# A change to a kernel

A Trainium2 kernel in raw Bass. Each change is traced through the code before it is run; then its result is given, and at the end why.

## The inputs

From the reference program:

~~~python
kernel_name = 'mk_recurrent_d2_jaxref_r8_6437e5'
~~~

The reference program's inputs, by name, type and shape:

~~~text
L0_attn_hidden_states: float32 [4, 1024, 256]
L0_attn_Wq: float32 [256, 256]
L0_attn_bq: float32 [256]
L0_attn_Wk: float32 [128, 256]
L0_attn_bk: float32 [128]
L0_attn_Wv: float32 [128, 256]
L0_attn_bv: float32 [128]
L0_attn_Wo: float32 [256, 256]
L0_attn_bo: float32 [256]
L0_attn_rand_matrix: float32 [8, 16]
L0_ffn_wg: float32 [8, 256]
L0_ffn_w1: float32 [8, 256, 352]
L0_ffn_w2: float32 [8, 176, 256]
L1_attn_Wq: float32 [256, 256]
L1_attn_bq: float32 [256]
L1_attn_Wk: float32 [256, 256]
L1_attn_bk: float32 [256]
L1_attn_Wv: float32 [256, 256]
L1_attn_bv: float32 [256]
L1_attn_Wo: float32 [256, 256]
L1_attn_bo: float32 [256]
L1_ffn_gate_w: float32 [16, 256]
L1_ffn_expert_gate_up: float32 [16, 352, 256]
L1_ffn_expert_down: float32 [16, 256, 176]
L1_ffn_shared_gate_up: float32 [1408, 256]
L1_ffn_shared_down: float32 [256, 704]
L1_ffn_shared_gate_vec: float32 [1, 256]
~~~

## The kernel

This version passes the check below. Parts that the changes do not touch are left out, as marked.

~~~python
from contextlib import ExitStack, contextmanager
import concourse.bass as bass
from concourse import mybir
F32 = mybir.dt.float32
F32R = mybir.dt.float32r
BF16 = mybir.dt.bfloat16
ALU = mybir.AluOpType
ACT = mybir.ActivationFunctionType
AX = mybir.AxisListType
P = 128
BATCH, SEQ, HID = 4, 1024, 256
TOKENS = BATCH * SEQ
TILES = TOKENS // P
KT = HID // P
CHUNK = 512
CHUNKS = TOKENS // CHUNK
TPC = CHUNK // P
HEADS, D = 16, 16
KV_HEADS = 8
QK_HEADS = HEADS + KV_HEADS
SHARE = -2.0 * (HEADS // KV_HEADS) / D
RF = D // 2
POS_TILES = SEQ // P
EPS = 1e-5
NEG = -1e30
ROUND = 1.5 * 2.0 ** 23
TWO_PI = 6.283185005187988
MID = 176
E0, TOP0 = 8, 2
E1, TOP1 = 16, 4
RW1 = E1 + 2
SHARED = 704
MIDS = -(-SHARED // P)
HALF = MID // 2
# ... lines 35 to 41 stand in the diff
QK_TILES = 2 * HID // P
STACK = 4 * D
ROWS = STACK + 2
ROUNDS = GROUPS * BATCH
PADDED = 96
SPAN = SEQ // CHUNK
@contextmanager
def phase(nc, shared=None):
    if shared is not None:
        yield shared
        return
# ... lines 53 to 56 left out
def new_semaphore(nc, ctx, name):
# ... lines 58 to 60 left out
class Steps:
    def __init__(self, eng, sem):
        self.eng, self.sem, self.n, self.base = eng, sem, 0, 0
    def link(self, ins):
        self.n += 1
        ins.then_inc(self.sem, 1)
        self.eng.wait_ge(self.sem, self.base + self.n)
def three_passes(pe, out, w_hi, w_lo, x_hi, x_lo, kt, first=True, last=True, check=False):
    n = 0
    for k in range(kt):
        for w, x in ((w_hi, x_hi), (w_hi, x_lo), (w_lo, x_hi)):
            ins = pe.matmul(out, w(k), x(k), start=first and n == 0, stop=last and n == 3 * kt - 1,
                            skip_group_check=check)
            n += 1
    return ins
def tile_statistics(nc, ctx, tag, x_sb, mean_rstd):
    stats = ctx.enter_context(nc.sbuf_tensor(f"{tag}_stats", [P, 2, 6], F32))
    stats_step, aggr_step = new_semaphore(nc, ctx, f"{tag}_stats_step"), new_semaphore(nc, ctx, f"{tag}_aggr_step")
    def count(dve, t):
        dve.bn_stats(stats[:, t % 2, :], x_sb[:, t, :]).then_inc(stats_step, 1)
        dve.wait_ge(stats_step, t + 1)
        dve.bn_aggr(mean_rstd[:, t, :], stats[:, t % 2, :]).then_inc(aggr_step, 1)
    return count, aggr_step
def standardise(nc, tag, mean_rstd, statistics, load=None, shared=None):
    LOADS = TILES // 4
    with phase(nc, shared) as (ctx, block):
        def sem(name):
            return new_semaphore(nc, ctx, f"{tag}_{name}")
# ... lines 89 to 97 left out
        def _(dve):
# ... lines 99 to 102 left out
            dve.wait_ge(aggr_step, TILES)
# ... lines 104 to 106 left out
            dve.reciprocal(mean_rstd[:, :, 1], mean_rstd[:, :, 1]).then_inc(mr_done, 1)
            dve.wait_ge(mr_done, 1)
        @block.scalar
        def _(act):
            act.wait_ge(stats_done, 1)
            act.activation(mean_rstd[:, :, 1], mean_rstd[:, :, 1], ACT.Sqrt).then_inc(root_done, 1)
def split_weights(nc, tag, pairs, loads, scale=(), shared=None):
    with phase(nc, shared) as (ctx, block):
        w_in = new_semaphore(nc, ctx, f"{tag}_w_in")
        hi_done = new_semaphore(nc, ctx, f"{tag}_hi_done")
        lo_done = new_semaphore(nc, ctx, f"{tag}_lo_done")
        scaled = new_semaphore(nc, ctx, f"{tag}_scaled")
        @block.sync
        def _(sp):
            for dst, src in loads:
                sp.dma_start(dst, src).then_inc(w_in, 16)
        @block.vector
        def _(dve):
            dve.wait_ge(w_in, 16 * len(loads))
            for dst, src, factor in scale:
                dve.tensor_scalar(dst, src, factor, None, ALU.mult).then_inc(scaled, 1)
            if scale:
                dve.wait_ge(scaled, len(scale))
            for raw, hi, lo in pairs:
                dve.tensor_copy(hi, raw).then_inc(hi_done, 1)
            for n, (raw, hi, lo) in enumerate(pairs):
                dve.wait_ge(hi_done, n + 1)
                dve.tensor_tensor(lo, raw, hi.bitcast(F32), ALU.subtract).then_inc(lo_done, 1)
            if pairs:
                dve.wait_ge(lo_done, len(pairs))
def in_steps(eng, *stages, tiles=TILES, first=None):
    most = max(lag for lag, _ in stages)
    first = first or POS_TILES
    assert most <= first and first % POS_TILES == 0
    def step(n):
        for lag, stage in stages:
            if lag <= n < tiles + lag:
                stage(n - lag, (n - lag) % POS_TILES, (n - lag) // POS_TILES)
    for n in range(first):
        step(n)
    whole = tiles // POS_TILES
    with eng.Fori(first // POS_TILES, whole) as b:
        for i in range(POS_TILES):
            for lag, stage in stages:
                back = -(-(lag - i) // POS_TILES) if lag > i else 0
                stage(b * POS_TILES + (i - lag), (i - lag) % POS_TILES, b - back if back else b)
    for n in range(whole * POS_TILES, tiles + most):
        step(n)
def late(t, n):
# ... lines 156 to 162 stand in the diff
        def sem(name):
            return new_semaphore(nc, ctx, f"fa_{name}")
        def sb(name, shape, dt=F32):
            return ctx.enter_context(nc.sbuf_tensor(f"fa_{name}", shape, dt))
        def ps(name, shape, n):
            return [ctx.enter_context(nc.psum_tensor(f"fa_{name}{i}", shape, F32)) for i in range(n)]
        BATCHED = 4
        xn = sb("xn", [P, 2, HID])
        st_hi, st_lo = sb("st_hi", [P, 2, HID], F32R), sb("st_lo", [P, 2, HID], F32R)
        qk, rot_a, rot_b, rot, sq, rotT = (sb(x, [P, 2, NQK]) for x in ("qk", "rot_a", "rot_b", "rot", "sq", "rotT"))
        v = sb("v", [P, TILES, KV_HEADS * D])
        n2, inv = sb("n2", [P, POS_TILES, QK_HEADS]), sb("inv", [P, POS_TILES, QK_HEADS])
        p_sb = sb("p_sb", [P, POS_TILES, QK_HEADS, RF])
# ... lines 176 to 205 stand in the diff
        @block.vector
        def _(dve):
            def normalise(t, i, b):
                if late(t, 2):
                    dve.wait_ge(xT_done, t - 1)
                    dve.wait_ge(kept[i % 2], (t - i % 2) * 8)
                dve.tensor_scalar(xn[:, i % 2, :], tile_of(x_sb, t), mean_rstd[:, bass.ds(t, 1), 0],
                                  mean_rstd[:, bass.ds(t, 1), 1], ALU.subtract, ALU.mult).then_inc(xn_done, 1)
            def low_half(t, i, b):
                dve.wait_ge(hi_done, t + 1)
                dve.tensor_tensor(st_lo[:, i % 2, :], psT[i % 2][:, 0:HID], st_hi[:, i % 2, :].bitcast(F32), ALU.subtract)\
                   .then_inc(lo_done, 1)
            def square_norm(t, i, b):
                dve.wait_ge(sq_done, t + 1)
                dve.tensor_reduce(n2[:, i, :], sq[:, i % 2, :].rearrange("p (h d) -> p h d", d=D), AX.X, ALU.add)\
                   .then_inc(n2_done, 1)
            def bounded_norm(t, i, b):
# ... lines 223 to 226 left out
            def inverse_norm(t, i, b):
# ... lines 228 to 231 left out
            def in_turns(t, i, b):
# ... lines 233 to 239 left out
            def whole_turns(t, i, b):
# ... lines 241 to 243 left out
            def fraction(t, i, b):
                dve.wait_ge(turns_part, t * 2 + 2)
                a = turns[:, i % 2, :, :]
                dve.tensor_tensor(a, a, whole[:, i % 2, :, :], ALU.subtract).then_inc(turns_done, 1)
            def differences(t, i, b):
# ... lines 249 to 253 left out
                dve.tensor_tensor(apart[:, i % 2, :, :, :], q4, k4, ALU.subtract).then_inc(apart_done, 1)
            def sine_sums(t, i, b):
                dve.wait_ge(sines_done, t + 1)
                if late(t, 2):
                    dve.wait_ge(weighed_done, t - 1)
                dve.tensor_reduce(A[:, i % 2, :, :], apart[:, i % 2, :, :, :], AX.X, ALU.add).then_inc(A_done, 1)
            def centre(t, i, b):
                dve.wait_ge(A_done, t + 1)
                dve.tensor_scalar(A[:, i % 2, :, :], A[:, i % 2, :, :], RF / 2.0, None, ALU.subtract).then_inc(centred, 1)
            def weigh(t, i, b):
                dve.wait_ge(centred, t + 1)
                dve.wait_ge(v_out, t + 1)
                if late(t, 2):
                    dve.wait_ge(sums_done, t - 1)
# ... lines 268 to 294 stand in the diff
                    act.wait_ge(p_done, t - 1)
                act.activation(rotT[:, i % 2, :], psR[:, 0:NQK], ACT.Copy).then_inc(rotT_out, 1)
            def keep_p(t, i, b):
                act.wait_ge(p_done, t + 1)
                if late(t, POS_TILES):
                    act.wait_ge(turns_done, t - (POS_TILES - 1))
                act.activation(p_sb[:, i, :, :].rearrange("p h f -> p (h f)"), psP[:, 0:QK_HEADS * RF], ACT.Copy).then_inc(p_out, 1)
            def norm(t, i, b):
                if i % BATCHED == BATCHED - 1:
                    some = slice(i - BATCHED + 1, i + 1)
                    act.wait_ge(n2_done, t + 1)
                    if late(t, POS_TILES):
                        act.wait_ge(turns_done, t - (POS_TILES - 1))
                    act.activation(inv[:, some, :], n2[:, some, :], ACT.Sqrt).then_inc(norm_done, BATCHED)
            def sines(t, i, b):
                s = apart[:, i % 2, :, :, :]
                act.wait_ge(apart_done, t + 1)
                act.activation(s, s, ACT.Sin, scale=TWO_PI / 2).then_inc(sine_done, 1)
            def squares(t, i, b):
                s = apart[:, i % 2, :, :, :]
                act.wait_ge(sine_done, t + 1)
                act.activation(s, s, ACT.Square).then_inc(sines_done, 1)
            def take_out(t, i, b):
                act.wait_ge(sums_done, t + 1)
# ... lines 319 to 330 stand in the diff
                pool.wait_ge(qk_out, t + 1)
                if late(t, 2):
                    pool.wait_ge(rotT_done, t - 1)
                q3, a3, b3 = (x[:, i % 2, :].rearrange("p (h d) -> p h d", d=D) for x in (qk, rot_a, rot_b))
                cos_i = cos[:, i, :].unsqueeze(1).broadcast_to([P, QK_HEADS, D])
                pool.tensor_tensor(a3, q3, cos_i, ALU.mult).then_inc(rot_parts, 1)
                for half in range(2):
                    sin_i = sin[:, i, half * RF:half * RF + RF].unsqueeze(1).broadcast_to([P, QK_HEADS, RF])
                    other = (1 - half) * RF
                    pool.tensor_tensor(b3[:, :, half * RF:half * RF + RF], q3[:, :, other:other + RF], sin_i, ALU.mult)\
                        .then_inc(rot_parts, 1)
                pool.wait_ge(rot_parts, t * 3 + 3)
                pool.tensor_tensor(rot[:, i % 2, :], rot_a[:, i % 2, :], rot_b[:, i % 2, :], ALU.add).then_inc(rot_done, 1)
            pool.memset(ones[:].bitcast(F32), 1.0).then_inc(ones_done, 1)
            pool.memset(blank[:, :], 0.0).then_inc(ones_done, 1)
            in_steps(pool, (1, rotate), first=16)
        @block.tensor
        def _(pe):
            def transpose(t, i, b):
                pe.wait_ge(xn_done, t + 1)
                if late(t, 2):
                    pe.wait_ge(lo_done, t - 1)
                for k in range(KT):
                    ins = pe.transpose(psT[i % 2][:, k * P:(k + 1) * P], xn[:, i % 2, k * P:(k + 1) * P], ident[:])
# ... lines 355 to 370 stand in the diff
                    pe.wait_ge(rotT_out, t)
                for k in range(NQK // P):
                    ins = pe.transpose(psR[:, k * P:(k + 1) * P], rot[:, i % 2, k * P:(k + 1) * P], ident[:])
                ins.then_inc(rotT_done, 1)
            def random_projection(t, i, b):
                pe.wait_ge(rotT_out, t + 1)
                if late(t, 1):
                    pe.wait_ge(p_out, t)
                for k in range(NQK // P):
# ... lines 380 to 385 stand in the diff
                if late(t, 1):
                    pe.wait_ge(out_done, t)
# ... lines 388 to 394 stand in the diff
    assert BUFS == TPC == QK_TILES
    NV = HID + RW1
    with phase(nc, shared) as (ctx, block):
        def sem(name):
            return new_semaphore(nc, ctx, f"ps_{name}")
        def sb(name, shape, dt=F32):
            return ctx.enter_context(nc.sbuf_tensor(f"ps_{name}", shape, dt))
        def ps(name, shape, n):
            return [ctx.enter_context(nc.psum_tensor(f"ps_{name}{i}", shape, F32)) for i in range(n)]
        xn = sb("xn", [P, 2, HID])
        st_hi, st_lo = sb("st_hi", [P, BUFS, HID], F32R), sb("st_lo", [P, BUFS, HID], F32R)
        v_st = sb("v_st", [P, BUFS, HEADS, STRIP])
        qk_hi, qk_lo = sb("qk_hi", [P, BUFS, CHUNK], F32R), sb("qk_lo", [P, BUFS, CHUNK], F32R)
        psT, psV, psK = ps("psT", [P, HID], 2), ps("psV", [P, CHUNK], 2), ps("psK", [P, CHUNK], BUFS)
        xn_done, xT_done, hi_done, lo_done, kept, v_done, v_out, logits_out, pads_done, qk_done, qkhi_out, qklo_out = (
            sem(x) for x in ("xn_done", "xT_done", "hi_done", "lo_done", "kept", "v_done", "v_out", "logits_out", "pads_done",
# ... lines 411 to 416 left out
        def _(dve):
            def normalise(t, i, b):
                if late(t, 2):
                    dve.wait_ge(xT_done, t - 1)
                    dve.wait_ge(rows_kept[i % 2], (t - i % 2) * 8)
                dve.tensor_scalar(xn[:, i % 2, :], tile_of(x_sb, t), mean_rstd[:, bass.ds(t, 1), 0],
                                  mean_rstd[:, bass.ds(t, 1), 1], ALU.subtract, ALU.mult).then_inc(xn_done, 1)
            def low_half(t, i, b):
                dve.wait_ge(hi_done, t + 1)
                if late(t, BUFS):
                    dve.wait_ge(kept, (t - BUFS) * 2 + 2)
                    dve.wait_ge(v_done, t - (BUFS - 1))
                dve.tensor_tensor(st_lo[:, i % BUFS, :], psT[i % 2][:], st_hi[:, i % BUFS, :].bitcast(F32), ALU.subtract)\
                   .then_inc(lo_done, 1)
            def values(t, i, b):
                dve.wait_ge(v_done, t + 1)
                if late(t, BUFS):
                    dve.wait_ge(v_stored[i % BUFS], (t - i % BUFS) * 4)
                dve.tensor_tensor(v_st[:, i % BUFS, :, 0:D], psV[i % 2][:, 0:HID].rearrange("p (h d) -> p h d", d=D),
                                  bias_v[:].rearrange("p (h d) -> p h d", d=D), ALU.add).then_inc(v_out, 1)
            def qk_low_half(k, i, b):
# ... lines 438 to 441 left out
                dve.scalar_tensor_tensor(qk_lo[:, m, :], psK[m][:], bias_qk[:, m:m + 1], qk_hi[:, m, :].bitcast(F32),
                                         ALU.add, ALU.subtract).then_inc(qklo_out, 1)
# ... lines 444 to 446 left out
        def _(act):
            def high_half(t, i, b):
                act.wait_ge(xT_done, t + 1)
                if late(t, BUFS):
                    act.wait_ge(kept, (t - BUFS) * 2 + 2)
                    act.wait_ge(v_done, t - (BUFS - 1))
                act.activation(st_hi[:, i % BUFS, :], psT[i % 2][:], ACT.Copy).then_inc(hi_done, 1)
            def keep_logits(t, i, b):
                act.wait_ge(v_out, t + 1)
                act.activation(tile_of(logits, t), psV[i % 2][:, HID:NV], ACT.Copy).then_inc(logits_out, 1)
            def qk_high_half(k, i, b):
                m = i % BUFS
                act.wait_ge(qk_done, k + 1)
                if late(k, BUFS):
                    act.wait_ge(qk_stored[m], (k - m) * 8)
                act.activation(qk_hi[:, m, :], psK[m][:], ACT.Identity, bias=bias_qk[:, m:m + 1]).then_inc(qkhi_out, 1)
            def save(t, i, b):
# ... lines 464 to 466 left out
                for half, XT in enumerate((XT_hi, XT_lo)):
                    act.dma_start(xt_dram[half].rearrange("(b s) p k n -> b s p k n", s=SPAN)[bass.ds(b, 1), i // TPC]
                                  .rearrange("a p k n -> p (a k) n"), XT[:, :, bass.ds(t * P, CHUNK)].bitcast(F32)).then_inc(saved, 16)
# ... lines 470 to 472 left out
        def _(pool):
            for b in range(BUFS):
                pool.memset(v_st[:, b, :, D:D + 1], 1.0).then_inc(pads_done, 1)
                pool.memset(v_st[:, b, :, D + 1:STRIP], 0.0).then_inc(pads_done, 1)
            def keep(t, i, b):
# ... lines 478 to 483 left out
        def _(pe):
            def transpose(t, i, b):
                pe.wait_ge(xn_done, t + 1)
                if late(t, 2):
                    pe.wait_ge(lo_done, t - 1)
                for k in range(KT):
                    ins = pe.transpose(psT[i % 2][:, k * P:(k + 1) * P], xn[:, i % 2, k * P:(k + 1) * P], ident[:])
                ins.then_inc(xT_done, 1)
            def values_and_logits(t, i, b):
                pe.wait_ge(lo_done, t + 1)
                if late(t, 2):
                    pe.wait_ge(logits_out, t - 1)
                three_passes(pe, psV[i % 2][:, 0:NV], lambda k: st_hi[:, i % BUFS, k * P:(k + 1) * P],
                             lambda k: st_lo[:, i % BUFS, k * P:(k + 1) * P], lambda k: w_vr[0][:, k, :],
                             lambda k: w_vr[1][:, k, :], KT).then_inc(v_done, 1)
            def features(k, i, b):
# ... lines 500 to 505 left out
                three_passes(pe, psK[m][:], lambda j: w_qk[0][:, j, m * P:(m + 1) * P],
                             lambda j: w_qk[1][:, j, m * P:(m + 1) * P], lambda j: XT_hi[:, j, chunk],
                             lambda j: XT_lo[:, j, chunk], KT).then_inc(qk_done, 1)
            in_steps(pe, (0, transpose), (1, values_and_logits), (QK_LAG, features))
        @block.sync
        def _(sp):
            def store_v(t, i, b):
                sp.wait_ge(v_out, t + 1)
# ... lines 514 to 517 left out
            def store_qk(k, i, b):
                m = i % BUFS
                side, rows = m // KT, bass.ds(m % KT * P, P)
                first = i // TPC * CHUNK
                sp.wait_ge(qklo_out, k + 1)
                for half, st in enumerate((qk_hi, qk_lo)):
                    dst = qk_dram[half, side].rearrange("(b g) r n -> b (g r) n", g=GROUPS)[bass.ds(b, 1), rows, first:first + CHUNK]
                    sp.dma_start(dst.rearrange("a r n -> r (a n)"), st[:, m, :].bitcast(F32)).then_inc(qk_stored[m], 16)
            def keep_rows(t, i, b):
                sp.wait_ge(xn_done, t + 1)
                sp.dma_start(tile_of(x_sb, t), xn[:, i % 2, :]).then_inc(rows_kept[i % 2], 16)
            in_steps(sp, (0, keep_rows), (2, store_v), (QK_LAG + 1, store_qk))
            for i in range(2):
                sp.wait_ge(rows_kept[i], 8 * TILES)
            for b in range(BUFS):
                sp.wait_ge(v_stored[b], 16 * TILES // BUFS)
                sp.wait_ge(qk_stored[b], 32 * TILES // BUFS)
def route(nc, tag, logits, E, TOP, guard, NT, before, every, tile_ids, pos, wts, te, sig=None, shared=None):
    T = TILES
    with phase(nc, shared) as (ctx, block):
        def sem(name):
            return new_semaphore(nc, ctx, f"{tag}_{name}")
        def sb(name, shape, dt=F32):
            return ctx.enter_context(nc.sbuf_tensor(f"{tag}_{name}", shape, dt))
# ... lines 542 to 548 left out
        psR = ctx.enter_context(nc.psum_tensor(f"{tag}_psR", [P, CHUNK], F32))
# ... lines 550 to 558 left out
        def _(dve):
            s = Steps(dve, steps)
            s.link(dve.tensor_reduce(top[:, :], logits[:, :, 0:E], AX.X, ALU.max))
            dve.tensor_tensor(prob[:, :, :], logits[:, :, 0:E], over(top[:, :]), ALU.subtract).then_inc(shifted, 1)
# ... lines 563 to 581 left out
            while d < T:
                pairs = cum[:, :, :].rearrange("p (a b) e -> p a b e", b=2 * d)
                ins = dve.tensor_tensor(pairs[:, :, d:2 * d, :], pairs[:, :, d:2 * d, :],
# ... lines 585 to 602 left out
            while d < E:
                pairs = ends[:, :].rearrange("p (a b) -> p a b", b=2 * d)
# ... lines 605 to 648 left out
def sparse_experts(nc, tag, E, NT, te, w_hi, w_lo, xs_dram, ys_dram, ident, shared=None):
    XR, YR = 4, 4
    with phase(nc, shared) as (ctx, block):
        def sem(name):
            return new_semaphore(nc, ctx, f"{tag}_{name}")
        def sb(name, shape, dt=F32):
            return ctx.enter_context(nc.sbuf_tensor(f"{tag}_{name}", shape, dt))
        def ps(name):
            return [ctx.enter_context(nc.psum_tensor(f"{tag}_{name}{i}", [P, CHUNK], F32)) for i in range(2)]
        xs, ys = sb("xs", [P, XR, HID]), sb("ys", [P, YR, HID])
# ... lines 659 to 662 left out
        (xT_done, xhi_done, xlo_done, up_done, silu_done, h_done, hT_done, hhi_done, hlo_done, down_done, y_out) = (
            sem(x) for x in ("xT_done", "xhi_done", "xlo_done", "up_done", "silu_done", "h_done", "hT_done", "hhi_done", "hlo_done",
                             "down_done", "y_out"))
        x_in, stored = [sem(f"x_in{i}") for i in range(XR)], [sem(f"stored{i}") for i in range(YR)]
        @block.sync
        def _(sp):
            def load(t, i, b):
                row = sp.snap(t) if not isinstance(t, int) else t
# ... lines 671 to 674 left out
            def store(t, i, b):
                row = sp.snap(t) if not isinstance(t, int) else t
# ... lines 677 to 683 left out
        def _(pe):
# ... lines 685 to 711 left out
            def down(t, i, b):
# ... lines 713 to 717 left out
                for k in range(2):
                    first = KT * WU + k * HID
# ... lines 720 to 770 left out
def gate_first(nc, tag, y_dram, pos, wts, got, x_sb, s_sb, x1_dram, count, shared=None):
    with phase(nc, shared) as (ctx, block):
        def sem(name):
            return new_semaphore(nc, ctx, f"{tag}_{name}")
# ... lines 775 to 819 left out
def shared_and_gate(nc, tag, w_dram, xt_dram, y_dram, pos, wts, got, sig, x_dram, s_dram, out_dram, shared=None):
    NM = MIDS
    with phase(nc, shared) as (ctx, block):
        def sem(name):
            return new_semaphore(nc, ctx, f"{tag}_{name}")
        def sb(name, shape, dt=F32):
            return ctx.enter_context(nc.sbuf_tensor(f"{tag}_{name}", shape, dt))
# ... lines 827 to 845 left out
        def _(sp):
# ... lines 847 to 856 left out
            def store(g):
# ... lines 858 to 881 left out
        def _(act):
# ... lines 883 to 897 left out
            def first(t):
# ... lines 899 to 968 left out
        def _(pe):
# ... lines 970 to 982 left out
            def down(g, j):
# ... lines 984 to 987 left out
                for m in range(TPC):
                    ins = three_passes(pe, psY[g % 2][:, m, :], lambda k: h_hi[:, b, m * P:(m + 1) * P],
                                       lambda k: h_lo[:, b, m * P:(m + 1) * P],
                                       lambda k: w_hi[:, j, 2 * KT * P:WT], lambda k: w_lo[:, j, 2 * KT * P:WT], 1,
                                       first=j == 0 and m % 2 == 0, last=j == NM - 1, check=True)
# ... lines 993 to 1001 left out
def causal_attention(nc, qk_dram, v_dram, ident, mask_qk, ident_b, m_dram, ao_dram, pos, rows, xs_dram, sent, shared=None):
    SLOTS = 3
    with phase(nc, shared) as (ctx, block):
        def sem(name):
            return new_semaphore(nc, ctx, f"ca_{name}")
        def sb(name, shape, dt=F32):
            return ctx.enter_context(nc.sbuf_tensor(f"ca_{name}", shape, dt))
# ... lines 1009 to 1035 left out
        psO = ctx.enter_context(nc.psum_tensor("ca_psO", [P, CHUNK], F32))
# ... lines 1037 to 1054 left out
        def first(n):
# ... lines 1056 to 1130 left out
        def _(dve):
            def unit(n, slot, u):
# ... lines 1133 to 1136 left out
                dst = part[:, k0 // CHUNK, h0:h0 + nh, qt]
# ... lines 1138 to 1206 left out
        def _(pe):
# ... lines 1208 to 1227 left out
            def scores(n, slot, s, h):
# ... lines 1229 to 1232 left out
                pe.matmul(psS[tile % SLOTS][:, off:CHUNK], KS[:, slot, h, kt * P:(kt + 1) * P],
                          QS[:, slot, h, c * CHUNK + off:(c + 1) * CHUNK], start=True, stop=True).then_inc(s_done, 1)
# ... lines 1235 to 1303 left out
            pe.wait_ge(ones_done, SLOTS)
            rounds(pe, both, front, back)
def project_out(nc, tag, o_tile, keep, s_dram, ident, wo_dram, bo_dram, scale, E, w_dram, w_hi, w_lo, shared=None):
    with phase(nc, shared) as (ctx, block):
        def sem(name):
            return new_semaphore(nc, ctx, f"{tag}_{name}")
        def sb(name, shape):
            return ctx.enter_context(nc.sbuf_tensor(f"{tag}_{name}", shape, F32))
        BUFS, RAW = 4, 2
# ... lines 1313 to 1319 left out
        psT = [ctx.enter_context(nc.psum_tensor(f"{tag}_psT{i}", [P, HID], F32)) for i in range(2)]
# ... lines 1321 to 1328 left out
        def _(sp):
            def load(t, i, b):
                if late(t, BUFS):
                    sp.wait_ge(oT_done, t - (BUFS - 1))
                src = o_tile(b, i)
                sp.dma_start(o_st[:, i % BUFS, :].rearrange("p (g n) -> p g n", g=src.shape[1]), src)\
                    .then_inc(staged[i % BUFS], 16)
            def weights(t, i, b):
# ... lines 1337 to 1343 left out
                sp.dma_start(raw[:, r, :], w_dram[bass.ds(at, 1)].rearrange("a p n -> p (a n)")).then_inc(raw_in[r], 16)
            sp.dma_start(wo[:], wo_dram).then_inc(wo_in, 16)
            sp.dma_start(bo[:], bo_dram.partition_broadcast(P)).then_inc(bo_in, 16)
            in_steps(sp, (0, load), (0, weights))
        @block.tensor
        def _(pe):
# ... lines 1350 to 1356 left out
            def project(t, i, b):
# ... lines 1358 to 1366 left out
        def _(act):
            def take(t, i, b):
# ... lines 1369 to 1371 left out
                act.activation(oT[:, i % 2, :], psT[i % 2][:], ACT.Copy).then_inc(oT_out, 1)
            def high(t, i, b):
# ... lines 1374 to 1378 left out
                act.activation(w_hi[:, bass.ds(e, 1), :].rearrange("p a n -> p (a n)"), raw[:, r, :], ACT.Copy).then_inc(hiw_done, 1)
            def store(t, i, b):
                row = act.snap(t) if not isinstance(t, int) else t
# ... lines 1382 to 1386 left out
            else:
                in_steps(act, (0, take), (0, high), (2, store))
                for i in range(BUFS):
                    act.wait_ge(stored[i], 16 * TILES // BUFS)
        @block.vector
        def _(dve):
            def add_bias(t, i, b):
# ... lines 1394 to 1396 left out
                dst = s_sb[:, i % BUFS, :] if keep is None else tile_of(keep, t)
                dve.scalar_tensor_tensor(dst, psS[i % 2][:], scale, bo[:], ALU.mult, ALU.add).then_inc(s_out, 1)
            def low(t, i, b):
# ... lines 1400 to 1405 left out
                dve.tensor_tensor(w_lo[:, one, :].rearrange("p a n -> p (a n)"), raw[:, r, :],
                                  w_hi[:, one, :].rearrange("p a n -> p (a n)").bitcast(F32), ALU.subtract).then_inc(low_done, 1)
            dve.wait_ge(bo_in, 16)
            in_steps(dve, (1, add_bias), (0, low))
            dve.wait_ge(low_done, E)
def build(nc, a, out):
    x_v = a["x"].rearrange("(t p) n -> t p n", p=P)
    out_v = out.rearrange("b (t p) n -> (b t) p n", p=P)
    def dram(name, shape):
        return nc.dram_tensor(name, shape, F32, kind="Internal").ap()
    s1_dram = dram("s1_scratch", [TILES, P, HID])
    o_dram = dram("o_scratch", [BATCH, HEADS, SEQ, D])
    qk_dram = dram("qk_scratch", [2, 2, ROUNDS, GH * D, SEQ])
    v_dram = dram("v_scratch", [ROUNDS, POS_TILES, P, GH * STRIP])
    m_dram = dram("m_scratch", [2, GH * POS_TILES, P])
# ... lines 1421 to 1437 stand in the diff
        ident = sb(top, "ident", [P, P])
        mean_rstd = sb(top, "mean_rstd", [P, TILES, 2])
        logits = sb(top, "logits", [P, TILES, RW1])
        before, every = sb(top, "before", [P, P]), sb(top, "every", [P, P])
        tile_ids = sb(top, "tile_ids", [1, SLOTS1])
        pos = [sb(top, f"pos{n}", [P, TILES, k], mybir.dt.uint32) for n, k in enumerate((TOP0, TOP1))]
        wts = [sb(top, f"wts{n}", [P, TILES, k]) for n, k in enumerate((TOP0, TOP1))]
        te = [sb(top, f"te{n}", [1, s], mybir.dt.int32) for n, s in enumerate((SLOTS0, SLOTS1))]
        sig = sb(top, "sig", [P, TILES])
        sent = [[new_semaphore(nc, top, f"sent{n}_{i}") for i in range(8)] for n in range(2)]
        got = [[new_semaphore(nc, top, f"got{n}_{i}") for i in range(4)] for n in range(2)]
        def row(ap):
            return ap.rearrange("(a n) -> a n", a=1)
        with ExitStack() as held:
            x_sb = sb(held, "x_sb", [P, TILES, HID])
            with ExitStack() as first:
                s0 = sb(first, "s0", [P, TILES, HID])
# ... lines 1455 to 1476 stand in the diff
                                                                nc.sbuf_tensor("ffn0_lo", [P, E0, WE], F32R)))
                    with phase(nc) as both:
                        slots = route(nc, "r0", logits[:, :, 0:E0], E0, TOP0, 1e-20, SLOTS0, before[:], every[:],
                                      tile_ids[:, 0:SLOTS0], pos[0], wts[0], te[0][:, :], shared=both)
                        dispatch(nc, slots, pos[0], xn, xs_dram[0], sent[0], TOP0, both)
                        project_out(nc, "po0", lambda s, i: o_rows[bass.ds(s, 1), i].rearrange("a p n -> p a n"), s0, None, ident,
                                    a["wo0"], a["bo0"], SHARE, E0, a["ffn0"], w_hi, w_lo, both)
                    sparse_experts(nc, "f0", E0, SLOTS0, te[0], w_hi, w_lo, xs_dram[0], ys_dram[0], ident)
                W3 = 3 * HID
                w_raw = sb(first, "wqkvr1_raw", [P, KT, W3 + RW1])
                wqk = [sb(first, f"wqk1_{half}", [P, KT, 2 * HID], F32R) for half in ("hi", "lo")]
                wvr = [sb(first, f"wvr1_{half}", [P, KT, HID + RW1], F32R) for half in ("hi", "lo")]
# ... lines 1489 to 1517 left out
def masks(nc, ident_b, mask_qk, shared=None):
# ... lines 1519 to 1532 left out
def kernel(**inputs):
# ... lines 1534 to 1537 left out
    def kmajor(m):
        return np.ascontiguousarray(m.reshape(KT, P, -1).transpose(1, 0, 2))
    def per_expert(up, down):
        packed = np.zeros((up.shape[0], P, WE), up.dtype)
        packed[:, :, :KT * WU] = up.reshape(-1, KT, P, WU).transpose(0, 2, 1, 3).reshape(-1, P, KT * WU)
        packed[:, :HALF, KT * WU:] = down.reshape(-1, 2, HALF, HID).transpose(0, 2, 1, 3).reshape(-1, HALF, 2 * HID)
        return packed
    def in_tiles(gate, up, down):
        pad = MIDS * P - SHARED
        gate, up = (np.concatenate([m, np.zeros((HID, pad), m.dtype)], 1) for m in (gate, up))
        down = np.concatenate([down, np.zeros((pad, HID), down.dtype)], 0)
        packed = np.zeros((MIDS, P, WT), gate.dtype)
        gu = np.stack([gate, up]).reshape(2, KT, P, MIDS, P)
        packed[:, :, :2 * KT * P] = gu.transpose(3, 2, 0, 1, 4).reshape(MIDS, P, 2 * KT * P)
# ... lines 1552 to 1560 stand in the diff
    for h in range(P // D):
        rblk[h * D:(h + 1) * D, h, :] = w["L0_attn_rand_matrix"].T
    a["rblk"] = rblk.reshape(P, P // D * RF)
    inv_freq = (1.0 / 10000.0 ** (np.arange(0, D, 2, dtype=np.float32) / np.float32(D))).astype(np.float32)
    angle = (np.arange(SEQ, dtype=np.float32)[:, None] * inv_freq[None, :]).reshape(POS_TILES, P, RF).transpose(1, 0, 2)
    a["cos"] = np.concatenate([np.cos(angle), np.cos(angle)], -1).astype(np.float32)
    a["sin"] = np.concatenate([-np.sin(angle), np.sin(angle)], -1).astype(np.float32)
    a["before"], a["every"] = np.triu(np.ones((P, P), np.float32), 1), np.ones((P, P), np.float32)
    a["tile_ids"] = np.arange(SLOTS1, dtype=np.float32)
    a["ffn0"] = per_expert(w["L0_ffn_w1"], w["L0_ffn_w2"])
    a["ffn1"] = per_expert(w["L1_ffn_expert_gate_up"].transpose(0, 2, 1), w["L1_ffn_expert_down"].transpose(0, 2, 1))
# ... lines 1572 to 1584 left out
~~~

## The check

Each version is built for the chip and then run in the instruction-level simulator with its race detector on. The run must end, and the outputs must be finite and agree with the reference within bounds. A version can fail by a data race, a semaphore race, a deadlock, NaN or inf, wrong values, a read of memory that it has not written, or a refusal by the build. The simulator fills memory that was never written with NaN and refuses most reads of bytes that still belong to an earlier tile.

## Change 1, to the kernel above

~~~diff
--- before.py
+++ after.py
@@ -35,7 +35,9 @@
 WU = 2 * MID
 WE = KT * WU + 2 * HID
 WT = 2 * KT * P + HID
+W0 = HID + 2 * KV_HEADS * D + E0
 SLOTS0, SLOTS1 = TOKENS * TOP0 // P + E0 - 1, TOKENS * TOP1 // P + E1 - 1
+EMPTY = [-(-s // TILES) for s in (SLOTS0, SLOTS1)]
 GH = 4
 GROUPS = HEADS // GH
 STRIP = 32
@@ -156,7 +158,7 @@
     return not (isinstance(t, int) and t < n)
 def tile_of(ap, t):
     return ap[:, bass.ds(t, 1), :].rearrange("p a n -> p (a n)")
-def first_attention(nc, x_sb, rows, mean_rstd, empty, logits, wr, wqkv, bias, cos, sin, rblk, ident, o_dram, shared=None):
+def first_attention(nc, x_sb, rows, mean_rstd, xs_dram, logits, w_all, bias, cos, sin, rblk, ident, o_dram, shared=None):
     NQ, NQK = HEADS * D, QK_HEADS * D
     NE = E0
     with phase(nc, shared) as (ctx, block):
@@ -176,30 +178,37 @@
         turns, whole = (sb(x, [P, 2, QK_HEADS, RF]) for x in ("turns", "whole"))
         apart = sb("apart", [P, 2, HEADS, KV_HEADS, RF])
         weighed = sb("weighed", [P, 2, KV_HEADS, NQ])
-        ones = sb("ones", [1, P], F32R)
+        ones = sb("ones", [2, P], F32R)
+        b_hi, b_lo, b_two = sb("b_hi", [2, W0], F32R), sb("b_lo", [2, W0]), sb("b_two", [2, W0], F32R)
         A = sb("A", [P, 2, HEADS, KV_HEADS])
         out = sb("out", [P, 2, NQ])
-        blank = sb("blank", [P, 1024])
+        blank = sb("blank", [P, EMPTY[1] * HID])
         psT, psQ = ps("psT", [P, CHUNK], 2), ps("psQ", [P, CHUNK], 2)
-        psL, psR, psP, psO = (ps(x, [P, CHUNK], 1)[0] for x in ("psL", "psR", "psP", "psO"))
-        (xn_done, xT_done, hi_done, lo_done, logits_done, logits_out, qkv_done, qk_out, v_out, rot_parts, rot_done, sq_done, n2_done,
+        psV, psR, psP, psO = (ps(x, [P, CHUNK], 1)[0] for x in ("psV", "psR", "psP", "psO"))
+        (xn_done, xT_done, hi_done, lo_done, qk_done, qk_out, v_done, v_out, logits_out, bias_part, rot_parts, rot_done, sq_done, n2_done,
          norm_done, norm_part, inv_done, rotT_done, rotT_out, p_done, p_out, turns_part, turns_done, apart_done, sine_done, sines_done, A_done, centred, weighed_done,
          sums_done, out_done, ones_done) = (sem(x) for x in (
-             "xn_done", "xT_done", "hi_done", "lo_done", "logits_done", "logits_out", "qkv_done", "qk_out", "v_out", "rot_parts",
+             "xn_done", "xT_done", "hi_done", "lo_done", "qk_done", "qk_out", "v_done", "v_out", "logits_out", "bias_part", "rot_parts",
              "rot_done", "sq_done", "n2_done", "norm_done", "norm_part", "inv_done", "rotT_done", "rotT_out", "p_done", "p_out", "turns_part", "turns_done",
              "apart_done", "sine_done", "sines_done", "A_done", "centred", "weighed_done", "sums_done", "out_done", "ones_done"))
         kept, stored, emptied = [sem("kept0"), sem("kept1")], [sem("stored0"), sem("stored1")], sem("emptied")
         @block.sync
         def _(sp):
+            sp.wait_ge(ones_done, 2)
             def keep(t, i, b):
                 sp.wait_ge(xn_done, t + 1)
                 sp.dma_start(tile_of(rows, t), xn[:, i % 2, :]).then_inc(kept[i % 2], 16)
+            def empty(t, i, b):
+                for xs, wide in zip(xs_dram, EMPTY):
+                    sp.dma_start(xs.rearrange("(p t) n -> p t n", p=P)[:, bass.ds(t * wide, wide), :].rearrange("p t n -> p (t n)"),
+                                 blank[:, 0:wide * HID]).then_inc(emptied, 16)
             def store(t, i, b):
                 seq = sp.snap(b) if not isinstance(b, int) else b
                 sp.wait_ge(out_done, t + 1)
                 sp.dma_start(o_dram[bass.ds(seq, 1), :, i * P:(i + 1) * P, :].rearrange("b h s d -> s (b h) d"),
                              out[:, i % 2, :].rearrange("p (h d) -> p h d", d=D)).then_inc(stored[i % 2], 16)
-            in_steps(sp, (1, keep), (11, store), first=16)
+            in_steps(sp, (0, empty), (1, keep), (13, store), first=16)
+            sp.wait_ge(emptied, 32 * TILES)
             for i in range(2):
                 sp.wait_ge(kept[i], 8 * TILES)
                 sp.wait_ge(stored[i], 8 * TILES)
@@ -268,27 +277,34 @@
                 v4 = tile_of(v, t).rearrange("p (g d) -> p g d", d=D).unsqueeze(2).broadcast_to([P, KV_HEADS, HEADS, D])
                 a4 = A[:, i % 2, :, :].rearrange("p h g -> p g h").unsqueeze(3).broadcast_to([P, KV_HEADS, HEADS, D])
                 dve.tensor_tensor(weighed[:, i % 2, :, :].rearrange("p g (h d) -> p g h d", d=D), a4, v4, ALU.mult)                   .then_inc(weighed_done, 1)
-            in_steps(dve, (1, low_half), (9, sine_sums), (0, normalise), (6, in_turns), (9, centre), (2, bounded_norm),
-                     (6, whole_turns), (9, weigh), (2, inverse_norm), (6, fraction), (1, square_norm), (7, differences), first=16)
+            s = Steps(dve, bias_part)
+            s.link(dve.tensor_copy(b_hi[:, :], bias[:, :]))
+            s.link(dve.tensor_tensor(b_lo[:, :], bias[:, :], b_hi[:, :].bitcast(F32), ALU.subtract))
+            s.link(dve.tensor_scalar(b_lo[:, :], b_lo[:, :], ident[0:2, 1:2], None, ALU.mult))
+            s.link(dve.scalar_tensor_tensor(b_two[:, :], b_hi[:, :].bitcast(F32), ident[0:2, 0:1], b_lo[:, :], ALU.mult, ALU.add))
+            in_steps(dve, (1, low_half), (4, bounded_norm), (10, sine_sums), (4, inverse_norm), (0, normalise), (7, in_turns),
+                     (10, centre), (7, whole_turns), (10, weigh), (7, fraction), (2, square_norm), (8, differences), first=16)
         @block.scalar
         def _(act):
             def high_half(t, i, b):
                 act.wait_ge(xT_done, t + 1)
                 if late(t, 2):
-                    act.wait_ge(logits_done, t - 1)
+                    act.wait_ge(v_done, t - 1)
                 act.activation(st_hi[:, i % 2, :], psT[i % 2][:, 0:HID], ACT.Copy).then_inc(hi_done, 1)
             def keep_logits(t, i, b):
-                act.wait_ge(logits_done, t + 1)
-                act.activation(tile_of(logits, t), psL[:, 0:NE], ACT.Copy).then_inc(logits_out, 1)
+                act.wait_ge(v_done, t + 1)
+                act.activation(tile_of(logits, t), psV[:, KV_HEADS * D:KV_HEADS * D + NE], ACT.Copy).then_inc(logits_out, 1)
             def take_qkv(t, i, b):
-                act.wait_ge(qkv_done, t + 1)
+                act.wait_ge(qk_done, t + 1)
                 if late(t, 2):
                     act.wait_ge(rot_done, t - 1)
                 act.activation(qk[:, i % 2, :], psQ[i % 2][:, 0:NQK], ACT.Copy).then_inc(qk_out, 1)
                 if late(t, 2):
                     act.wait_ge(n2_done, t - 1)
                 act.activation(sq[:, i % 2, :], psQ[i % 2][:, 0:NQK], ACT.Square).then_inc(sq_done, 1)
-                act.activation(tile_of(v, t), psQ[i % 2][:, NQK:], ACT.Copy).then_inc(v_out, 1)
+            def take_v(t, i, b):
+                act.wait_ge(v_done, t + 1)
+                act.activation(tile_of(v, t), psV[:, 0:KV_HEADS * D], ACT.Copy).then_inc(v_out, 1)
             def keep_rotT(t, i, b):
                 act.wait_ge(rotT_done, t + 1)
                 if late(t, 2):
@@ -319,12 +335,8 @@
                 if late(t, 2):
                     act.wait_ge(stored[i % 2], (t - i % 2) * 8)
                 act.activation(out[:, i % 2, :], psO[:, 0:NQ], ACT.Copy).then_inc(out_done, 1)
-            act.wait_ge(ones_done, 2)
-            for dst, src in empty(blank):
-                act.dma_start(dst, src).then_inc(emptied, 16)
-            in_steps(act, (0, high_half), (1, take_qkv), (8, sines), (1, keep_logits), (2, keep_rotT), (10, take_out), (8, squares),
-                     (3, keep_p), (2, norm), first=16)
-            act.wait_ge(emptied, 16 * len(empty(blank)))
+            in_steps(act, (0, high_half), (1, take_qkv), (9, sines), (1, take_v), (1, keep_logits), (2, keep_rotT), (12, take_out),
+                     (9, squares), (3, keep_p), (3, norm), first=16)
         @block.gpsimd
         def _(pool):
             def rotate(t, i, b):
@@ -355,16 +367,16 @@
                 ins.then_inc(xT_done, 1)
             def project(t, i, b):
                 pe.wait_ge(lo_done, t + 1)
+                x = [lambda k: st_hi[:, i % 2, k * P:(k + 1) * P], lambda k: st_lo[:, i % 2, k * P:(k + 1) * P]]
+                if late(t, 2):
+                    pe.wait_ge(sq_done, t - 1)
+                three_passes(pe, psQ[i % 2][:, 0:NQK], *x, lambda k: w_all[0][:, k, 0:NQK], lambda k: w_all[1][:, k, 0:NQK], KT, last=False)
+                pe.matmul(psQ[i % 2][:, 0:NQK], ones[:], b_two[:, 0:NQK], start=False, stop=True).then_inc(qk_done, 1)
                 if late(t, 1):
+                    pe.wait_ge(v_out, t)
                     pe.wait_ge(logits_out, t)
-                x = [lambda k: st_hi[:, i % 2, k * P:(k + 1) * P], lambda k: st_lo[:, i % 2, k * P:(k + 1) * P]]
-                if late(t, 2):
-                    pe.wait_ge(v_out, t - 1)
-                three_passes(pe, psQ[i % 2][:], *x, lambda k: wqkv[0][:, k, :], lambda k: wqkv[1][:, k, :], KT, last=False)
-                pe.matmul(psQ[i % 2][:], ones[:], bias[0][:], start=False, stop=False)
-                pe.matmul(psQ[i % 2][:], ones[:], bias[1][:], start=False, stop=True).then_inc(qkv_done, 1)
-                three_passes(pe, psL[:, 0:NE], *x, lambda k: wr[0][:, k, :], lambda k: wr[1][:, k, :], KT)\
-                    .then_inc(logits_done, 1)
+                three_passes(pe, psV[:, 0:W0 - NQK], *x, lambda k: w_all[0][:, k, NQK:], lambda k: w_all[1][:, k, NQK:], KT, last=False)
+                pe.matmul(psV[:, 0:W0 - NQK], ones[:], b_two[:, NQK:], start=False, stop=True).then_inc(v_done, 1)
             def transpose_rotated(t, i, b):
                 pe.wait_ge(rot_done, t + 1)
                 if late(t, 1):
@@ -380,6 +392,7 @@
                     ins = pe.matmul(psP[:, k * 64:(k + 1) * 64], rotT[:, i % 2, k * P:(k + 1) * P], rblk[:],
                                     start=k == 0, stop=True, skip_group_check=True)
                 ins.then_inc(p_done, 1)
+            pe.wait_ge(bias_part, 4)
             pe.wait_ge(ones_done, 2)
             def sum_groups(t, i, b):
                 pe.wait_ge(weighed_done, t + 1)
@@ -388,7 +401,7 @@
                 for g in range(KV_HEADS):
                     ins = pe.matmul(psO[:, 0:NQ], ident[:], weighed[:, i % 2, g, :], start=g == 0, stop=g == KV_HEADS - 1)
                 ins.then_inc(sums_done, 1)
-            in_steps(pe, (1, project), (0, transpose), (2, transpose_rotated), (10, sum_groups), (3, random_projection), first=16)
+            in_steps(pe, (1, project), (0, transpose), (2, transpose_rotated), (11, sum_groups), (3, random_projection), first=16)
 def project_second(nc, x_sb, mean_rstd, XT_hi, XT_lo, logits, w_qk, w_vr, bias_qk, bias_v, ident, qk_dram, v_dram, xt_dram, shared=None):
     BUFS = 4
     QK_LAG = 5
@@ -1421,17 +1434,8 @@
     ao_dram = dram("ao_scratch", [ROUNDS, POS_TILES, P, GH * D])
     x1_dram = dram("x1_scratch", [TILES, P, HID])
     xt_dram = dram("xt_scratch", [2, CHUNKS, P, KT, CHUNK])
-    xs_dram = [dram(f"xs{n}_scratch", [s * P, HID]) for n, s in enumerate((SLOTS0, SLOTS1))]
+    xs_dram = [dram(f"xs{n}_scratch", [EMPTY[n] * TILES * P, HID]) for n in range(2)]
     ys_dram = [dram(f"ys{n}_scratch", [s * P, HID]) for n, s in enumerate((SLOTS0, SLOTS1))]
-    def empty(blank):
-        wide = blank.shape[1] // HID
-        pairs = []
-        for xs, slots in zip(xs_dram, (SLOTS0, SLOTS1)):
-            rows = xs.rearrange("(p t) n -> p t n", p=P)
-            for t in range(0, slots, wide):
-                n = min(wide, slots - t)
-                pairs.append((rows[:, t:t + n, :].rearrange("p t n -> p (t n)"), blank[:, 0:n * HID]))
-        return pairs
     with ExitStack() as top:
         def sb(ctx, name, shape, dt=F32):
             return ctx.enter_context(nc.sbuf_tensor(name, shape, dt))
@@ -1455,22 +1459,19 @@
                 with ExitStack() as c2:
                     xn = sb(c2, "xn0", [P, TILES, HID])
                     with ExitStack() as c3:
-                        wqkv_raw, wr_raw = sb(c3, "wqkv0_raw", [P, KT, 512]), sb(c3, "wr0_raw", [P, KT, E0])
-                        wqkv = [sb(c3, f"wqkv0_{half}", [P, KT, 512], F32R) for half in ("hi", "lo")]
-                        wr = [sb(c3, f"wr0_{half}", [P, KT, E0], F32R) for half in ("hi", "lo")]
-                        rblk, bias_raw = sb(c3, "rblk", [P, 64]), sb(c3, "bias0_raw", [1, 512])
-                        bias = [sb(c3, f"bias0_{half}", [1, 512], F32R) for half in ("hi", "lo")]
+                        w_raw = sb(c3, "wqkvr0_raw", [P, KT, W0])
+                        w_all = [sb(c3, f"wqkvr0_{half}", [P, KT, W0], F32R) for half in ("hi", "lo")]
+                        rblk, bias_raw = sb(c3, "rblk", [P, 64]), sb(c3, "bias0_raw", [2, W0])
                         cos, sin = sb(c3, "cos", [P, POS_TILES, D]), sb(c3, "sin", [P, POS_TILES, D])
                         with phase(nc) as start:
-                            split_weights(nc, "w0", [(wqkv_raw[:], wqkv[0][:], wqkv[1][:]), (wr_raw[:], wr[0][:], wr[1][:]),
-                                                     (bias_raw[:], bias[0][:], bias[1][:])], [
-                                (ident[:], a["ident"]), (wqkv_raw[:], a["wqkv0"]), (wr_raw[:], a["wr0"]), (rblk[:], a["rblk"]),
-                                (bias_raw[:], row(a["bias0"])), (cos[:], a["cos"]), (sin[:], a["sin"]), (before[:], a["before"]),
+                            split_weights(nc, "w0", [(w_raw[:], w_all[0][:], w_all[1][:])], [
+                                (ident[:], a["ident"]), (w_raw[:], a["wqkvr0"]), (rblk[:], a["rblk"]),
+                                (bias_raw[:], a["bias0"].partition_broadcast(2)), (cos[:], a["cos"]), (sin[:], a["sin"]), (before[:], a["before"]),
                                 (every[:], a["every"]), (tile_ids[:], row(a["tile_ids"]))], shared=start)
                             standardise(nc, "ln0", mean_rstd, lambda ctx: tile_statistics(nc, ctx, "ln0", x_sb, mean_rstd),
                                         lambda sp, i: sp.dma_start(x_sb[:, 4 * i:4 * i + 4, :],
                                                                    x_v[4 * i:4 * i + 4].rearrange("t p n -> p t n")), start)
-                        first_attention(nc, x_sb, xn, mean_rstd, empty, logits[:, :, 0:E0], wr, wqkv, bias, cos, sin, rblk, ident,
+                        first_attention(nc, x_sb, xn, mean_rstd, xs_dram, logits[:, :, 0:E0], w_all, bias_raw, cos, sin, rblk, ident,
                                         o_dram)
                     o_rows = o_dram.rearrange("b h s d -> (b h s d)").rearrange("(b t p n) -> b t p n", b=BATCH, p=P, n=HID)
                     w_hi, w_lo = (c2.enter_context(t) for t in (nc.sbuf_tensor("ffn0_hi", [P, E0, WE], F32R),
@@ -1552,9 +1553,8 @@
         packed[:, :, 2 * KT * P:] = down.reshape(MIDS, P, HID)
         return packed
     a = {"x": w["L0_attn_hidden_states"].reshape(TOKENS, HID), "ident": np.eye(P, dtype=np.float32)}
-    a["wqkv0"] = kmajor(np.concatenate([w["L0_attn_Wq"], w["L0_attn_Wk"], w["L0_attn_Wv"]], 0).T)
-    a["bias0"] = np.concatenate([w["L0_attn_bq"], w["L0_attn_bk"], w["L0_attn_bv"]])
-    a["wr0"] = kmajor(w["L0_ffn_wg"].T)
+    a["wqkvr0"] = kmajor(np.concatenate([w["L0_attn_Wq"], w["L0_attn_Wk"], w["L0_attn_Wv"], w["L0_ffn_wg"]], 0).T)
+    a["bias0"] = np.concatenate([w["L0_attn_bq"], w["L0_attn_bk"], w["L0_attn_bv"], np.zeros(E0, np.float32)])
     a["wo0"], a["bo0"] = kmajor(w["L0_attn_Wo"].T), w["L0_attn_bo"]
     a["wo1"], a["bo1"] = kmajor(w["L1_attn_Wo"].T), w["L1_attn_bo"]
     rblk = np.zeros((P, P // D, RF), np.float32)
~~~

### Trace

1. Hunks in order.
   - Constants: `W0` = 256+256+8 = 520. `SLOTS0` = 71 and `SLOTS1` = 143, so `EMPTY` = [3, 5].
   - Signature: takes `xs_dram`, `w_all` and a raw `bias`.
   - Buffers: `ones` gets two partitions; `b_hi`, `b_lo`, `b_two` are new; `blank` is 1280 wide; bank `psL` becomes `psV`; `qk_done`, `v_done` and `bias_part` are new names.
   - SP: `empty` stage, and store lag 13.
   - DVE: four bias steps and new lags.
   - ACT: `take_v` split off, zeroing DMAs removed, new lags.
   - PE: `project` rewritten, wait on `bias_part`, `sum_groups` lag 11.
   - build: larger `xs_dram`; merged weights and bias; `split_weights` with one pair.
   - kernel: `wqkvr0`, and `bias0` with eight zeros.

2. Do the bias rows come out right? `bias_raw` [2,520] is filled by `a["bias0"].partition_broadcast(2)` in the earlier phase; `split_weights` waits `16 * len(loads)` = 144 for 9 loads on one semaphore, the full sum. `b_hi` is the rounded copy, and `b_lo` = bias − `b_hi`. Multiplying by `ident[0:2, 1:2]` = (0,1) leaves the low part on partition 1 only. `b_hi` times `ident[0:2, 0:1]` = (1,0) plus `b_lo` gives high on partition 0 and low on partition 1. `ones` [2,128] sums both. Each step is linked, which matters because the Trainium skill's VectorE page says the pipeline flush alone does not make a same-engine read-after-write safe. `s.link` waits 1, 2, 3, 4, and PE waits 4 before its first step. All operands start at partition 0. Values are right.

3. Column map. `w_all` columns: Q 0–255, K 256–383, V 384–511, router 512–519. `psQ[:, 0:384]` receives Q and K. `psV[:, 0:136]` receives V at 0–127 and logits at 128–135; `take_v` reads 0:128 and `keep_logits` 128:136. The router bias is zero, so logits are unchanged. N is 384 and 136, each within one bank. Banks: psT 2, psQ 2, psV, psR, psP, psO make 8.

4. Accumulation groups. Each group starts with `start` on its first matmul, `last=False`, and ends in the bias matmul with `stop=True`. Is `psV` still being read when `start` hits it? For t ≥ 1 `pe.wait_ge(v_out, t)` and `logits_out, t` cover both ACT readers of tile t−1. For `psQ`, `sq_done, t - 1` covers tile t−2; the `qk` copy stands before the square on ACT, whose queue is strict FIFO. Disjoint from a collision.

5. `st_hi` slots: `high_half(t)` waits `v_done` ≥ t−1, that is project(t−2), whose V matmuls are the last readers. `low_half` follows through `hi_done`. `psT` is guarded by `lo_done, t - 1`. Covered.

6. Lags on the norm path. `square_norm(t)` is at DVE step t+2, and the batched `norm` for tile 3 at ACT step 6 needs `n2_done` 4 from DVE step 5. The bodies of `bounded_norm` and `inverse_norm` are left out; for tile 3 they run at DVE step 7, ahead of `in_turns(0)` in the same step. Tile 7: `norm` at ACT step 10, bounded at DVE step 11, `in_turns(4)` at DVE step 11. Reuse: `norm` of tile 11 at ACT step 14 waits `turns_done` 4, fraction(3) at DVE step 10. `keep_p(8)` at ACT step 11 waits `turns_done` 1, from DVE step 7. Slot 0 of `n2` is rewritten by tile 8 at DVE step 10, after that engine's step 7 needed the norm. No cycle here.

7. Sine path. `differences(t)` at DVE t+8; `sines` and `squares` at ACT t+9; `sine_sums`, `centre`, `weigh` at DVE t+10; `sum_groups` at PE t+11; `take_out` at ACT t+12; `store` at SP t+13. Is the same-step wait harmful? `sum_groups(t)` waits `out_done` t, from take_out(t−1) at ACT step t+11. Before it ACT needs transpose(t+11), project(t+10) and transpose_rotated(t+9), all ahead of `sum_groups` in PE's step, plus differences(t+2) from DVE step t+10. It closes. `differences(t)` and `sine_sums(t-2)` share DVE step t+8, with sine_sums listed first. In `in_turns(t)` at t+7, `differences(t-2)` was at t+6.

8. The square path. `take_qkv(t)` at ACT t+1 waits `n2_done` t−1, square_norm(t−2) at DVE step t. DVE step t needs from ACT at most step t−1: `low_half(t-1)`, squares(t−10), norm(t−4), sq(t−2). No cycle.
   `normalise(t)` needs `keep(t-2)` at SP step t−1; SP's previous store(t−15) needs ACT step t−3. `take_out(t)` needs store(t−2) at SP step t+11, itself fed by ACT step t+10. The lags are at most 13, below `first=16`; the loop then runs b = 2, 3, and a drain covers steps 32 to 44.

9. Zeroing. `xs_dram` views have 96 and 160 rows per partition; t = 0 takes 0:3 and 0:5, t = 17 takes 51:54 and 85:90, t = 31 takes 93:96 and 155:160. All rows are covered, including the 71·128 and 143·128 that are used. `blank` is 1280 wide = 5·256. SP first waits `ones_done` 2, Pool's two memsets. Final count is 64 DMAs × 16 = 1024 = `32 * TILES`; only the full sum is waited on, so sharing one semaphore does not give an early pass. Destinations are disjoint. Removed ACT waits are replaced by SP's. The readers of the larger tensors are left out; the first rows keep their meaning.

10. SBUF, in bytes per partition.
   - Top: 512+256+2304+1024+572+768+768+856+128 = 7188.
   - `x_sb`, `s0`, `xn0`: 3·32768 = 98304.
   - c3: weights 3·4160 = 12480, `rblk` 256, bias 2080, cos and sin 1024: 15840.
   - Attention: xn 2048, st 4096, six pairs 18432, v 16384, n2 and inv 1536, p_sb 6144, turns 3072, apart 8192, weighed 16384, ones 512, b_* 6240, A 1024, out 2048, blank 5120: 91232.
   - Sum 212564. The Trainium skill's SBUF page gives about 208 KiB usable, 212992.
   That leaves about 270 bytes. Rounding each size to 32 bytes adds 12, to 64 bytes under 200; a coarser rounding would overrun, and the printed lines show none.

11. Remaining legality. Pool and DMA touch no PSUM. The bias matmul operands `ones` and `b_two` are both F32R with two partitions. `tensor_scalar` takes a [2,1] fp32 pointer scalar. `ident` is loaded in the start phase. `t * wide` in a `bass.ds` resembles `t * P` elsewhere.

12. Forecast. The riskiest new access is PE overwriting the single bank `psV`; `pe.wait_ge(v_out, t)` with `logits_out, t` closes it. The slot and lag traces close. What remains is the SBUF margin of about 270 bytes, which fits by the printed sum. A pass is the more likely outcome, with a refusal for space as the main alternative.

Verdict before the run: it passes the check (chance of passing: 77 in 100).

### Result

The version passed the check. It also gave the right result on a Trainium2 chip.

## Why change 1 passed

A near version deadlocked:

~~~text
DeadlockException: Deadlock detected!
simulate(): machine quiescent with 6 timeline(s) still parked — deadlock:
  Core 0: DVE waits for an instruction of its own.
  The program has branches, so an instruction said to be still to come may never run.
  Core 0: DVE is stuck at I-691 (TensorScalarPtr, kernel.py:247): fa_inv_done (Sem157) is 0 and must be >= 1. DVE I-697 (Reciprocal, kernel.py:240) would add 4, but comes 5 instructions after this wait, on the same engine; 5 more instructions would add to it.
[cut]
~~~

From that version to this one:

~~~diff
--- before.py
+++ after.py
@@ -283,6 +283,6 @@
             s.link(dve.tensor_scalar(b_lo[:, :], b_lo[:, :], ident[0:2, 1:2], None, ALU.mult))
             s.link(dve.scalar_tensor_tensor(b_two[:, :], b_hi[:, :].bitcast(F32), ident[0:2, 0:1], b_lo[:, :], ALU.mult, ALU.add))
-            in_steps(dve, (1, low_half), (10, sine_sums), (0, normalise), (7, in_turns), (10, centre), (4, bounded_norm),
-                     (7, whole_turns), (10, weigh), (4, inverse_norm), (7, fraction), (2, square_norm), (8, differences), first=16)
+            in_steps(dve, (1, low_half), (4, bounded_norm), (10, sine_sums), (4, inverse_norm), (0, normalise), (7, in_turns),
+                     (10, centre), (7, whole_turns), (10, weigh), (7, fraction), (2, square_norm), (8, differences), first=16)
         @block.scalar
         def _(act):
~~~

The tightest place is the DVE order. `norm` runs only when `i % BATCHED == BATCHED - 1`, so tiles 0 to 3 are served together at tile 3. With ACT's `(3, norm)` that is ACT step 6, fed by `square_norm(3)` at DVE step 5 through `(2, square_norm)`. `(4, bounded_norm)` and `(4, inverse_norm)` bring tile 3 to DVE step 7, the same step in which `(7, in_turns)` starts tile 0. The old lags, 2 for the norms and 6 for `in_turns`, left one whole step; now list order alone separates producer from consumer.

The line that keeps it right is `in_steps(dve, (1, low_half), (4, bounded_norm), (10, sine_sums), (4, inverse_norm), (0, normalise), (7, in_turns),`.

The near version has the same lags but lists `(7, in_turns)` before both norm stages. Its message says DVE I-691 waits for `fa_inv_done` >= 1 while DVE I-697, a Reciprocal that would add 4, comes 5 instructions later on the same engine. I-691 is likely in `in_turns` and I-697 in `inverse_norm`; those bodies are left out. The rule comes from the message and the code: an engine's wait cannot be met by an increment that the same engine issues later.

The trace in hindsight. The forecast was right. Step 6 decided it: tile 3's norm stages run at DVE step 7 "ahead of `in_turns(0)` in the same step", which is exactly what the near version reverses. 

Step 6 rested on left-out bodies of `bounded_norm`, `inverse_norm` and `in_turns`, and said so for the first two; the near run's message supplies the `fa_inv_done` wait. Step 12 ranked the single bank `psV` as the riskiest access; `pe.wait_ge(v_out, t)` and `pe.wait_ge(logits_out, t)` close it, but the near run shows that the DVE order was the tighter place.

The pass settles the open doubt of step 10: the build fits, with 212564 bytes against about 208 KiB. The chip run gave the right result too.

To carry over. When a change moves stage lags of a software pipeline in which one stage works in batches, compute the step of the batch's last tile and the step of its first consumer; if both fall in the same step on one in-order engine, check that the producer is listed first.
